# A change to a kernel

A Trainium2 kernel in raw Bass. Each change is traced through the code before it is run; then its result is given, and at the end why.

## The inputs

From the reference program:

~~~python
kernel_name = 'mk_seq_postln_d1_jaxref_r4_5884d6'
~~~

The reference program's inputs, by name, type and shape:

~~~text
L0_attn_x: float32 [4, 2048, 256]
L0_attn_W_in: float32 [256, 1024]
L0_attn_conv_w: float32 [512, 4]
L0_attn_conv_b: float32 [512]
L0_attn_W_x: float32 [512, 48]
L0_attn_W_dt: float32 [16, 512]
L0_attn_b_dt: float32 [512]
L0_attn_A_log: float32 [512, 16]
L0_attn_D: float32 [512]
L0_attn_W_out: float32 [512, 256]
L0_ffn_w_gate: int32 [768, 256]
L0_ffn_w_up: int32 [768, 256]
L0_ffn_w_down: int32 [256, 768]
~~~

## The kernel

This version passes the check below. Parts that the changes do not touch are left out, as marked.

~~~python
from contextlib import ExitStack
import numpy as np
import concourse.bass as bass
from concourse import mybir
F32 = mybir.dt.float32
F32R = mybir.dt.float32r
F16 = mybir.dt.float16
I32 = mybir.dt.int32
ALU = mybir.AluOpType
ACT = mybir.ActivationFunctionType
P = 128
T = 512
TT = T // P
KCONV = 4
# ... lines 15 to 20 stand in the diff
           "o1": (13, 13, 14, 14), "conv1": (14,), "o2": (17, 17, 17, 18), "o3": (18, 18, 18, 18), "conv2": (19,),
           "res0": (20, 20), "res1": (23, 24), "x1t0": (26,), "conv3": (26,), "x1t1": (28,), "res2": (31, 31),
           "gate0": (32, 35), "res3": (32, 33), "gate1": (35, 35), "gate2": (36, 37), "gate3": (38, 38),
           "gate4": (38, 38), "gate5": (39, 39), "up0": (40, 44), "dtb": (42, 42, 43, 43), "up1": (45, 45),
           "up2": (45, 45), "dt0": (45,), "ct": (45,), "up3": (47, 47), "up4": (48, 48), "dt1": (49,),
           "up5": (49, 49), "dt2": (50,), "dt3": (51,), "down0": (53, 53, 53, 53, 53, 54), "xin0": (-9, -9),
# ... lines 27 to 43 left out
UPPER = LOWER = 2
TURN_AT, WEIGH_AT, ADD_AT, BACK_AT = (4, 4, 6, 7), (5, 7), (5, 7), (7, 9)
# ... lines 46 to 60 left out
DIAGONAL = FIRST_CONVS[0]
# ... lines 62 to 91 left out
def state_due(at, i, beat):
    n, off = divmod(beat - at, 4)
    if off:
        return None
    return (i, n) if n >= 0 else (i - 1, n + 16)
# ... lines 97 to 102 left out
def mamba_swiglu(nc, x, x_t, w_in, conv_w, conv_b, w_x, w_dt, b_dt, a_log, d_skip, w_out, w_gate_t, w_up_t,
                 w_down_t, out):
    rows, DM = x.shape
    DI = w_out.shape[0]
    NS = a_log.shape[1]
    R = w_dt.shape[0]
    HID = w_down_t.shape[0]
    SEQ = 2048
    NCH = rows // T
    PER_SEQ = SEQ // T
    KK, DB, HB = DM // P, DI // P, HID // P
    NH = NS * DB
    NUP, NLOW = NS * UPPER, NS * LOWER
    NSUM = (NS - 1) * LOWER
    HALF = UPPER * P
    DP = DB // 2
# ... lines 119 to 123 left out
    assert DB == TT == UPPER + LOWER == 4 and KK == 2 and HB == 6 and NS == 16 and R == 16
    XB, XC = 32, 64
    XD = P
    GROUP = P // KCONV
# ... lines 128 to 131 left out
    b_rows = nc.dram_tensor("b_rows", [2, NS, T], F32, kind="Internal").ap()
    with ExitStack() as ctx:
        def sb(name, shape, dt=F32):
            return ctx.enter_context(nc.sbuf_tensor(name, shape, dt))
        def bank(name):
            return ctx.enter_context(nc.psum_tensor(name, [P, T], F32))
        def sem(name):
            return ctx.enter_context(nc.semaphore(name))
        win_s = sb("win_s", [P, KK, 2 * DI])
        wx_s = sb("wx_s", [P, DB, XD])
        wdt_s = sb("wdt_s", [XD, DI])
# ... lines 143 to 149 stand in the diff
        a_s = sb("a_s", [P, DB, NS])
        diag_d = sb("diag_d", [P, DB, P])
        taps = sb("taps", [P, DB, GROUPS, GROUP])
        ident = sb("ident", [P, P])
        xt_s = sb("xt_s", [P, KK, T])
        xin = sb("xin", [P, DB, HALO + T + HALO])
# ... lines 156 to 163 stand in the diff
        dbu = sb("dbu", [P, DBU, T])
        da_ahead = sb("da_ahead", [P, AHEAD, T])
        h = sb("h", [P, 2, DB, T + SLIDE])
        acc = sb("acc", [P, 2, LOWER, DI])
        gt = sb("gt", [P, GT, DI])
        eye = gt[:, 0, 0:GROUP]
# ... lines 170 to 172 left out
        kb = sb("kb", [P, HB, T])
        xr = sb("xr", [P, 2, TT, DM])
        x1t = sb("x1t", [P, 2, KK, T], F32R)
        stats = sb("stats", [P, 10, TT])
# ... lines 177 to 182 left out
        win_loaded, res_loaded = sem("win_loaded"), sem("res_loaded")
        conv_loaded, w_loaded = sem("conv_loaded"), sem("w_loaded")
        small_loaded = sem("small_loaded")
        ones_set, wdt_zero = sem("ones_set"), sem("wdt_zero")
        ident_zero, ident_ready, tiles_set = sem("ident_zero"), sem("ident_ready"), sem("tiles_set")
        taps_ready, a_exp, a_ready, w_ready = sem("taps_ready"), sem("a_exp"), sem("a_ready"), sem("w_ready")
        da_ready, dbu_ready, h_ready = sem("da_ready"), sem("dbu_ready"), sem("h_ready")
        upper_turned, lower_turned = sem("upper_turned"), sem("lower_turned")
        gt_ready, gt_back, upper_done = sem("gt_ready"), sem("gt_back"), sem("upper_done")
        acc_begun, acc_done = sem("acc_begun"), sem("acc_done")
        first_loaded = [sem(f"first_loaded{m}") for m in range(DB)]
        direct_loaded, direct_ready = sem("direct_loaded"), sem("direct_ready")
        eye_ready, xs_loaded = sem("eye_ready"), sem("xs_loaded")
        xt_loaded, xin_ready = sem("xt_loaded"), sem("xin_ready")
        xin_filled, conv_filled, res_filled, dt_filled = [sem(f"{name}_filled") for name in ("xin", "conv", "res", "dt")]
        res_raw, conv_raw, u_ready, z_ready = sem("res_raw"), sem("conv_raw"), sem("u_ready"), sem("z_ready")
        first_res_ready, first_res_raw = sem("first_res_ready"), sem("first_res_raw")
        first_b_ready, rows_set = sem("first_b_ready"), sem("rows_set")
        xd_ready, ct_ready, dt_abs = sem("xd_ready"), sem("ct_ready"), sem("dt_abs")
        dt_exp, dt_ln = sem("dt_exp"), sem("dt_ln")
        relu_ready = sem("relu_ready")
        delta_ready, du_ready, b_written = sem("delta_ready"), sem("du_ready"), sem("b_written")
        b_loaded = [sem(f"b_loaded{n}") for n in range(2)]
        xr_loaded = [sem(f"xr_loaded{n}") for n in range(2)]
        kp_ready, diag_ready = sem("kp_ready"), sem("diag_ready")
        lower_done, res1_done = sem("lower_done"), sem("res1_done")
        upper_copied, lower_copied = sem("upper_copied"), sem("lower_copied")
        high_cut, high_ready, low_ready = sem("high_cut"), sem("high_ready"), sem("low_ready")
        gate_raw, gate_ready, hid_ready = sem("gate_raw"), sem("gate_ready"), sem("hid_ready")
        res2_done = sem("res2_done")
# ... lines 213 to 218 stand in the diff
        def integers(n):
            flat = (kb[:, KK:KK + 3, :].rearrange("p n t -> p (n t)"), z[:, 1, :, :].rearrange("p m t -> p (m t)"))[n]
            return flat[:, 0:KK * HID].rearrange("p (k n) -> p k n", k=KK)
        def row_of_b(n):
            return acc[:, 0, n, 0:P]
        def high16(k):
            return kb[:, HB - KK + k, :].bitcast(F16)[:, 0:T]
        squares = kb[:, HB - 1, :].bitcast(mybir.dt.bfloat16).rearrange("p (t d) -> p t d", t=TT)
        def xt_place(c):
            return kb[:, 0:KK, :] if isinstance(c, int) and c == 1 else xt_s[:, :, :]
# ... lines 229 to 235 left out
        def fill_bank(name):
            return fill_banks[BANK[name]]
# ... lines 238 to 258 left out
        LAST, LPAR = NCH - 1, (NCH - 1) % 2
        HALFT = T // 2
        NPAIR = HB // 2
        def tail_bank(name):
            return spare[TAIL[name]]
        def wait_tail(eng, name):
            eng.wait_ge(tail_filled, list(TAIL).index(name) + 1)
        def tile(t):
            return slice(t * P, (t + 1) * P)
        def half_of(t):
            return slice(t * HALFT, (t + 1) * HALFT)
        def h_at(c, n):
            return SLIDE - (c % PER_SEQ * (NS // 2) + n // 2)
        def h_times(c, n, m, first, last):
# ... lines 273 to 278 stand in the diff
            for i in range(NCH):
                step(i, i % 2)
        @block.sync
        def _(sp):
            def load_xt(c):
                sp.dma_start(xt_place(c), xt_v[:, :, bass.ds(c * T, T)]).then_inc(xt_loaded, 16)
            def tokens(flat, start):
                return flat[bass.ds(start, T * DM)].rearrange("(t p d) -> p t d", p=P, t=TT)
            def load_x(c, par):
                sp.dma_start(xr[:, par, :, :], tokens(x_flat, c * (T * DM))).then_inc(xr_loaded[par], 16)
            def store(c, par):
                sp.wait_ge(o_ready, TT * (c + 1))
                sp.dma_start(tokens(out_flat, c * (T * DM)), xr[:, par, :, :]).then_inc(out_stored, 16)
            def shift_xin(c, m):
# ... lines 293 to 296 left out
                for k in range(0, KCONV, 2 if isinstance(c, int) and c == 0 else 1):
                    sp.dma_start(tap_rows(c, m, slice(k, P, KCONV)), xin[:, m, k:k + T])\
                        .then_inc(first_loaded[m] if isinstance(c, int) and c == 0 else xs_loaded, 16)
            def write_b(c):
# ... lines 301 to 303 left out
                sp.dma_start(b_rows[c % 2, :, :], xd[XB:XB + NS, :]).then_inc(b_written, 16)
# ... lines 305 to 322 left out
            sp.dma_start(wx_s[:, :, XB:XB + NS], w_x_v[:, :, R:R + NS]).then_inc(small_loaded, 16)
            sp.dma_start(wx_s[:, :, XC:XC + NS], w_x_v[:, :, R + NS:R + 2 * NS]).then_inc(small_loaded, 16)
            sp.wait_ge(wdt_zero, 1)
            sp.dma_start(wdt_s[0:R, :], w_dt).then_inc(small_loaded, 16)
            sp.dma_start(wdt_s[R:R + 1, :], b_dt.rearrange("(a n) -> a n", a=1)).then_inc(small_loaded, 16)
            sp.dma_start(a_s[:, :, :], a_log.rearrange("(m p) n -> p m n", p=P)).then_inc(small_loaded, 16)
            sp.dma_start(d_s[:, :], d_skip).then_inc(small_loaded, 16)
            for m in FIRST_CONVS[1:]:
                shift_xin(0, m)
# ... lines 332 to 338 stand in the diff
            spread_b(0, 1)
            load_x(0, 0)
            load_x(1, 1)
            def sp_order(i):
                order = [(PIECE * DB * (p - 1), "b", p, i) for p in range(2, NB)]
                order += [(STORE_AT, "store", 0, i - 2), (STORE_AT + 6, "load x", 0, i)]
                if i + 1 < NCH:
                    order += [(NH - PIECE * DB + PIECE * DB * p, "next b", p, i) for p in range(2)]
                    order.append((max(READ_AT["dtb"], PIECE * DB * (NB - 2) + 1 - NH), "write b", 0, i + 1))
                if i + 2 < NCH:
                    order.append((max(FILL_AT["xin3"][-1], FILL_AT["res3"][-1], READ_AT[FIRST_RES[-1]] if i == 0 else 0) + 1, "xt", 0, i + 2))
                for c in range(i + 1, min(i + 3, NCH)):
                    for m in range(DB):
                        at = max(read_at(c, f"xin{m}") - 1, fill_at(c, f"conv{m - 1}")[-1] + 1 if m else -NH)
                        if 0 <= at + NH * (c - i - 1) < NH:
                            order.append((at + NH * (c - i - 1), "xin", m, c))
# ... lines 355 to 378 left out
            for t in range(TT):
                sp.wait_ge(o_ready, TT * (NCH - 1) + t + 1)
                sp.dma_start(out[(NCH - 1) * T + t * P:(NCH - 1) * T + (t + 1) * P, :], xr[:, (NCH - 1) % 2, t, :])\
                    .then_inc(out_stored, 16)
            sp.wait_ge(xt_loaded, 16 * NCH)
            sp.wait_ge(out_stored, 16 * (NCH - 1) + 16 * TT)
            sp.wait_ge(b_written, 16 * NCH)
        @block.tensor
        def _(pe):
# ... lines 388 to 420 left out
            def in_proj(c, name, m, k):
# ... lines 422 to 424 left out
                mm = nc.tensor.matmul(front_bank(c, name)[:, :], win_s[:, k, m * P:(m + 1) * P], xt_place(c)[:, k, :],
                                      start=(k == 0), stop=(k == KK - 1))
                if k == KK - 1:
                    mm.then_inc(filled(c, name)[0], 1)
            def conv(c, name, m):
# ... lines 430 to 436 left out
                for g in range(GROUPS):
                    mm = nc.tensor.matmul(front_bank(c, name)[g * GROUP:(g + 1) * GROUP, :], taps[:, m, g, :],
                                          tap_rows(c, m, slice(0, P))[:, g, :], start=True, stop=True)
                mm.then_inc(conv_filled, 1)
            def direct_conv():
# ... lines 442 to 444 left out
                for k in range(KCONV):
                    mm = nc.tensor.matmul(front_bank(0, f"conv{DIAGONAL}")[:, :], direct_d[:, k, :], xin[:, DIAGONAL, k:k + T],
                                          start=(k == 0), stop=(k == KCONV - 1))
                mm.then_inc(conv_filled, 1)
            def dt_b(c, par, part):
                m = FIRST_CONVS[part] if c == 0 else part
                if c == 0:
                    pe.wait_ge(conv_raw, part + 1)
# ... lines 453 to 456 left out
                mm = nc.tensor.matmul(front_bank(c, "dtb")[0:XD, :], wx_s[:, m, :], u[:, par, m, :],
                                      start=(part == 0), stop=(part == DB - 1))
                if part == DB - 1:
                    mm.then_inc(dt_filled, 1)
            def turn_c(c):
                pe.wait_ge(xd_ready, 2 * c + 2)
                wait_bank(c, "ct")
                for t in range(TT):
                    mm = nc.tensor.transpose(front_bank(c, "ct")[:, t * NS:(t + 1) * NS],
                                             xd[XC:XC + NS, t * P:(t + 1) * P], ident[XC:XC + NS, XC:XC + NS])
                mm.then_inc(dt_filled, 1)
# ... lines 468 to 472 left out
            def turn_sum(c, name, par, pair):
# ... lines 474 to 477 left out
                for k in range(2):
                    for t in range(LOWER):
                        m = 2 * pair + k
                        mm = turn_onto(fill_bank(name)[:, k * HALF + t * P:k * HALF + (t + 1) * P],
                                       acc[:, par, t, m * P:(m + 1) * P], k == 1 and t == LOWER - 1)
                mm.then_inc(kp_ready, 1)
            def turn_onto(dst, block, last):
                return nc.tensor.matmul(dst, lhsT=block, rhs=ident[:, :], is_transpose=True, start=False, stop=last,
                                        skip_group_check=True)
# ... lines 487 to 489 left out
            def out_proj(c, name, t, m):
                pe.wait_ge(upper_done if t < UPPER else lower_done, c * DP + m // 2 + 1)
                if m == 0:
                    wait_bank(c, name)
                mm = nc.tensor.matmul(fill_bank(name)[:, 0:DM], kb[:, m, t * P:(t + 1) * P], wout_s[:, m, :],
                                      start=(m == 0), stop=(m == DB - 1))
                if m == DB - 1:
                    mm.then_inc(kp_ready, 1)
            def turn_x1(c, name, par, k):
                wait_bank(c, name)
                for t in range(TT):
                    pe.wait_ge(x1_ready, c * TT + t + 1)
                    mm = nc.tensor.transpose(fill_bank(name)[:, t * P:(t + 1) * P],
                                             xr[:, par, t, k * P:(k + 1) * P], ident[:, :])
                mm.then_inc(kp_ready, 1)
            def hidden(c, name, w, n, k):
# ... lines 506 to 510 left out
                for half in range(2):
                    mm = nc.tensor.matmul(fill_bank(name)[:, :], w[:, k, n * P:(n + 1) * P], x1t[:, half, k, :],
                                          start=(k == 0 and half == 0), stop=(k == KK - 1 and half == 1))
                if k == KK - 1:
                    mm.then_inc(kp_ready, 1)
            def down(c, name, t, n):
                if t == 0:
# ... lines 518 to 524 stand in the diff
            def first_res(name, m, k):
                if k == 0:
                    wait_bank(0, f"first{m}")
                mm = nc.tensor.matmul(fill_bank(name)[:, :], win_s[:, k, (DB + m) * P:(DB + m + 1) * P],
                                      xt_place(0)[:, k, :], start=(k == 0), stop=(k == KK - 1))
                if k == KK - 1:
                    mm.then_inc(first_res_ready, 1)
            def fill_front(c, name, part):
                kind, n, par = name.rstrip("0123456789"), int(name[-1]) if name[-1].isdigit() else 0, c % 2
                if kind == "xin":
                    in_proj(c, name, n, part)
                elif kind == "res":
                    in_proj(c, name, DB + n, part)
                elif kind == "conv":
                    conv(c, name, n)
                elif kind == "dtb":
                    dt_b(c, par, part)
# ... lines 542 to 574 left out
            def turn(bank, i, n, t):
                for m in range(DB):
                    mm = nc.tensor.transpose(bank[:, m * P:(m + 1) * P], h_times(i, n, m, t * P, (t + 1) * P), ident[:, :])
                return mm
            def turn_upper(i, n, k):
                pe.wait_ge(h_ready, i * NH + (n + 1) * DB)
                after(pe, gt_ready, i * NUP + n * UPPER + k)
                turn(ht_upper, i, n, k).then_inc(upper_turned, 1)
            def turn_lower(i, n, k):
                pe.wait_ge(h_ready, i * NH + (n + 1) * DB)
                before = n * LOWER + k - 1
                if 0 <= before < LOWER:
                    pe.wait_ge(acc_begun, i * LOWER + before + 1)
                else:
                    after(pe, acc_done, i * NSUM + max(before - LOWER + 1, 0))
                turn(ht_lower, i, n, UPPER + k).then_inc(lower_turned, 1)
            def turn_back(i, par, n, k):
                if n == 0 and k == 0:
                    after(pe, upper_copied, i * DP)
                pe.wait_ge(gt_ready, i * NUP + n * UPPER + k + 1)
                for m in range(DB):
                    mm = nc.tensor.matmul(y_upper[m // 2][:, (m % 2) * HALF + k * P:(m % 2) * HALF + (k + 1) * P],
                                          lhsT=gt[:, (n * UPPER + k) % GT, m * P:(m + 1) * P], rhs=ident[:, :],
                                          is_transpose=True, start=(n == 0 and k == 0 and m % 2 == 0),
                                          stop=(n == NS - 1 and k == UPPER - 1 and m % 2 == 1),
                                          skip_group_check=True)
                mm.then_inc(gt_back, 1)
# ... lines 602 to 642 left out
            turn_c(0)
            for m in range(2, DB):
                dt_proj(0, f"dt{m}", m)
            pe.wait_ge(xd_ready, 2)
            pe.wait_ge(delta_ready, 1)
            pe.wait_ge(res_loaded, 16)
# ... lines 649 to 674 stand in the diff
                for m in range(DB):
                    mm = nc.tensor.matmul(tail_bank(name)[:, 0:DM], kb[:, m, tile(t)], wout_s[:, m, :],
                                          start=(m == 0), stop=(m == DB - 1))
                mm.then_inc(tail_filled, 1)
            def tail_turn_x1(name, half):
                pe.wait_ge(x1_ready, LAST * TT + 2 * half + 2)
                for k in range(KK):
                    for t in range(2):
                        mm = nc.tensor.transpose(tail_bank(name)[:, tile(2 * k + t)],
                                                 xr[:, LPAR, 2 * half + t, tile(k)], ident[:, :])
                mm.then_inc(tail_filled, 1)
            def tail_hidden(name, w, half, pair):
                pe.wait_ge(high_ready, LAST * KK + half + 1)
                pe.wait_ge(low_ready, LAST * KK + half + 1)
                for j in range(2):
                    for k in range(KK):
                        for part in range(2):
                            mm = nc.tensor.matmul(tail_bank(name)[:, half_of(j)], w[:, k, tile(2 * pair + j)],
                                                  x1t[:, part, k, half_of(half)], start=(k == 0 and part == 0),
# ... lines 694 to 703 stand in the diff
            for name in TAIL:
                kind, n = name[0], int(name[1])
                pair = int(name[3]) if kind in "gu" else 0
                if kind == "y":
                    tail_turn_y(name, n - 2)
                elif kind == "o":
                    if n == 1:
                        pe.wait_ge(gt_ready, NCH * NUP)
                    elif n == 2:
                        pe.wait_ge(acc_done, NCH * NSUM)
# ... lines 714 to 716 left out
                elif kind == "d":
                    pe.wait_ge(gate_raw, LAST * HB + (3, 3, 4, 4)[n])
                    pe.wait_ge(hid_ready, LAST * HB + (3, 3, 4, 4)[n])
                    tail_down(name, n)
                elif n == 0:
                    pe.wait_ge(res1_done, LAST * TT + min(2 + pair * 2, TT))
                    tail_hidden(name, wg_s if kind == "g" else wu_s, n, pair)
                else:
                    if pair:
                        pe.wait_ge(gate_raw, LAST * HB + pair)
                        pe.wait_ge(hid_ready, LAST * HB + pair)
                    tail_hidden(name, wg_s if kind == "g" else wu_s, n, pair)
        @block.scalar
        def _(act):
            def copy(dst, src):
                return nc.scalar.activation(dst, src, ACT.Copy)
            def front(c, par, beat):
                if beat == halo_at(c):
                    start = T + (HALO if c % PER_SEQ == 0 else 0)
                    after(act, xin_ready, c * (DB + 1))
                    copy(xin[:, :, 0:HALO], xin[:, :, start:start + HALO]).then_inc(xin_ready, 1)
# ... lines 738 to 742 left out
            def read_front(c, par, names):
                for name in names:
# ... lines 745 to 747 left out
                    if name[:3] == "xin":
                        act.wait_ge(xin_ready, c * (DB + 1) + 1)
                        copy(xin[:, m, HALO:HALO + T], b[:, :]).then_inc(xin_ready, 1)
                    elif name[:3] == "res":
                        if isinstance(c, int) and c == 1 and m == 0:
                            act.wait_ge(w_ready, 6)
                        after(act, lower_done, (c - 2) * DP + m // 2 + 1)
                        copy(z[:, par, m, :], b[:, :]).then_inc(res_raw, 1)
# ... lines 756 to 774 left out
            def soft_exp(c, par, m):
                act.wait_ge(dt_abs, c * DB + m + 1)
                nc.scalar.activation(delta[:, par, m, :], delta[:, par, m, :], ACT.Exp, scale=-1.0).then_inc(dt_exp, 1)
# ... lines 778 to 786 left out
            def silu_g(c, half):
                blocks = slice(half * HB // 2, (half + 1) * HB // 2)
                act.wait_ge(gate_raw, c * HB + (half + 1) * HB // 2)
                nc.scalar.activation(kb[:, blocks, :], kb[:, blocks, :], ACT.Silu).then_inc(gate_ready, 1)
            def minus_mean(c, which):
                act.wait_ge((res1_done, res2_done)[which], (c + which + 1) * TT)
                after(act, nmr_ready[which], c)
                nc.scalar.activation(neg_mean[:, which, :], row_sum[:, which, :], ACT.Copy, scale=-1.0 / DM)\
                    .then_inc(mean_ready[which], 1)
            def square(c, par, which, t):
                act.wait_ge(mean_ready[which], c + 1)
                nc.scalar.activation(squares[:, t, :], xr[:, par, t, :], ACT.Square, bias=neg_mean[:, which, t:t + 1],
                                     accum_out=sq[:, which, t:t + 1]).then_inc(sq_done[which], 1)
            def reciprocal_std(c, which):
                after(act, (x1_ready, o_ready)[which], TT * c)
                act.wait_ge(sq_done[which], TT * (c + 1))
                nc.scalar.activation(rstd[:, which, :], sq[:, which, :], ACT.Ln, bias=eps_s[:, 0:1], scale=1.0 / DM)\
                    .then_inc(rstd_step[which], 1)
                act.wait_ge(rstd_step[which], 2 * c + 1)
# ... lines 806 to 819 stand in the diff
                for pair in tiles_due("y upper", beat):
                    act.wait_ge(res2_done, TT * (c + 1))
                    act.wait_ge(gt_back, (c + 1) * NUP)
                    copy_y(pair, slice(0, HALF), y_upper[pair]).then_inc(upper_copied, 1)
                for name in due(K_FILLS, beat):
                    n = int(name[-1])
                    b = fill_bank(name)
                    if name[:2] == "yt":
                        act.wait_ge(kp_ready, c * NK + K_AT[name] + 1)
                        copy_y(n, slice(HALF, T), b).then_inc(lower_copied, 1)
                    elif name[:3] == "x1t":
                        act.wait_ge(kp_ready, c * NK + K_AT[name] + 1)
                        copy(high16(n), b[:, :]).then_inc(high_cut, 1)
                    elif name[:4] == "gate":
                        act.wait_ge(kp_ready, c * NK + K_AT[name] + 1)
                        nc.scalar.activation(kb[:, n, :], b[:, :], ACT.Copy, scale=W_SCALE)\
                            .then_inc(gate_raw, 1)
                for k in tiles_due("x1 cut", beat):
                    act.wait_ge(high_cut, c * KK + k + 1)
                    copy(x1t[:, 0, k, :], high16(k)).then_inc(high_ready, 1)
                norms(c, par, beat)
            def tail_std(which, t):
                after(act, (x1_ready, o_ready)[which], LAST * TT)
                act.wait_ge(mean_ready[which], LAST + t + 1)
                nc.scalar.activation(h[:, which, t, 0:DM], xr[:, LPAR, t, :], ACT.Square, bias=neg_mean[:, which, t:t + 1],
                                     accum_out=sq[:, which, t:t + 1]).then_inc(sq_done[which], 1)
                act.wait_ge(sq_done[which], TT * LAST + t + 1)
                nc.scalar.activation(rstd[:, which, t:t + 1], sq[:, which, t:t + 1], ACT.Ln, bias=eps_s[:, 0:1],
                                     scale=1.0 / DM).then_inc(rstd_step[which], 1)
                act.wait_ge(rstd_step[which], 2 * (LAST + t) + 1)
                nc.scalar.activation(rstd[:, which, t:t + 1], rstd[:, which, t:t + 1], ACT.Exp, scale=-0.5)\
                    .then_inc(rstd_step[which], 1)
            def tail_cut(half):
                wait_tail(act, f"x{half}")
                copy(tail_high(half), tail_bank(f"x{half}").rearrange("p (k t) -> p k t", k=KK)).then_inc(high_cut, 1)
                act.wait_ge(high_cut, LAST * KK + half + 1)
                copy(x1t[:, 0, :, half_of(half)], tail_high(half)).then_inc(high_ready, 1)
            def tail_gate(half, pair):
                name = f"g{half} {pair}"
                wait_tail(act, name)
# ... lines 860 to 865 stand in the diff
                for which in range(2):
                    for t in rows_due("square", which, beat):
                        square(c, par, which, t)
                for which in tiles_due("rstd", beat):
                    reciprocal_std(c, which)
            def exp(i, par, beat):
# ... lines 872 to 875 left out
                if slot is None:
                    dst, used = da[beat % 2], beat - 2
                    while ahead(used) is not None:
                        used -= 2
                else:
                    dst = da_ahead[:, slot, :]
                    window = SILUS.index(beat - slot - 1)
                    used = (SILUS[window - 1] - (0 if window else NH)) + 1 + slot
                after(act, h_ready, i * NH + used + 1)
                nc.scalar.activation(dst[:, :], delta[:, par, m, :], ACT.Exp, scale=a_s[:, m, n:n + 1])\
                    .then_inc(da_ready, 1)
            def weigh(i, par, n, k):
                if n == 0:
                    act.wait_ge(ct_ready, i + 1)
                act.wait_ge(upper_turned, i * NUP + n * UPPER + k + 1)
# ... lines 891 to 913 left out
            copy(xin[:, :, 0:HALO], xin[:, :, T:T + HALO]).then_inc(xin_ready, 1)
            read_front(0, 0, ["xin0"])
            for m in FIRST_CONVS[1:]:
                act.wait_ge(xin_ready, m + 2)
                for k in range(1, KCONV, 2):
                    act.dma_start(tap_rows(0, m, slice(k, P, KCONV)), xin[:, m, k:k + T]).then_inc(first_loaded[m], 16)
# ... lines 920 to 933 left out
            def between(i, par, at):
# ... lines 935 to 939 left out
                if first:
                    for part in [n for n, cast_at in enumerate(CAST_AT) if cast_at == at]:
                        cast(*divmod(part, 3))
                    for m, name in enumerate(FIRST_RES):
                        if READ_AT[name] == at:
                            act.wait_ge(first_res_ready, m + 1)
                            copy(z[:, 0, m, :], fill_bank(name)[:, :]).then_inc(first_res_raw, 1)
# ... lines 947 to 966 left out
            def step(i, par):
                first = i == 0
                for beat in range(NH):
# ... lines 970 to 976 left out
            for beat in range(NH):
                sums(NCH, NCH % 2, beat, False, True)
            for beat in range(NH):
                for slot in SLOTS:
                    norms(NCH - 2, NCH % 2, NH + beat + slot)
            tail_std(0, 0)
            tail_std(0, 1)
            tail_cut(0)
            tail_std(0, 2)
            tail_std(0, 3)
            nc.scalar.preload_act_table_set(SILU_SET)
# ... lines 988 to 996 stand in the diff
        @block.gpsimd
        def _(pool):
            nc.gpsimd.memset(ident[:, :], 0.0).then_inc(ident_zero, 1)
            pool.wait_ge(ident_zero, 1)
            nc.gpsimd.affine_select(out=ident[:, :], in_=ident[:, :], compare_op=ALU.not_equal, fill=1.0, base=0,
# ... lines 1002 to 1004 left out
            for m in range(DB):
                nc.gpsimd.tensor_scalar(diag_d[:, m, :], ident[:, :], d_s[:, m:m + 1], None, ALU.mult).then_inc(diag_ready, 1)
            def times_b(i, par, beat):
# ... lines 1008 to 1013 left out
                used = beat - DBU if beat >= DBU else max(b for b in range(NH) if b % DBU == beat) - NH
                after(pool, h_ready, i * NH + max(used, HELD.get(beat, used)) + 1)
                nc.gpsimd.tensor_tensor(dbu[:, beat % DBU, :], du[:, par, m, :],
                                        brep[:, n // PIECE % 2, n % PIECE, :], ALU.mult).then_inc(dbu_ready, 1)
# ... lines 1018 to 1037 left out
            def times_z(c, par, k):
# ... lines 1039 to 1043 left out
                blocks, times = slice(k % DP * 2, k % DP * 2 + 2), slice(0, HALF) if k < DP else slice(HALF, T)
                nc.gpsimd.tensor_tensor(kb[:, blocks, times], kb[:, blocks, times], z[:, par, blocks, times], ALU.mult)\
                    .then_inc(upper_done if k < DP else lower_done, 1)
            def step(i, par):
                first, last = [isinstance(i, int) and i == c for c in (0, NCH - 1)]
                for beat in range(NH):
# ... lines 1050 to 1052 left out
                    for which in [] if isinstance(i, int) and i < 2 else tiles_due("shift", NH + beat):
                        shift(i - 2, which)
                    for which in range(2):
                        for t in [] if first else rows_due("norm", which, beat):
                            normalise(i - 1, 1 - par, which, t)
                        for t in [] if isinstance(i, int) and i < 2 else rows_due("norm", which, NH + beat):
                            normalise(i - 2, par, which, t)
                    for k in [] if first else tiles_due("times z", beat):
                        times_z(i - 1, 1 - par, k)
                    for m in [] if last else tiles_due("add u", beat):
                        positive_part(i + 1, 1 - par, m)
                    for m in [] if last else tiles_due("times u", beat):
                        times_u(i + 1, 1 - par, m)
            steps(step)
            for beat in range(NH):
                for which in tiles_due("shift", NH + beat):
                    shift(NCH - 2, which)
# ... lines 1070 to 1081 stand in the diff
            def back(c, par, beat):
                for name in due(K_FILLS, beat):
                    n, m = K_AT[name], int(name[-1])
                    if name[:2] == "up":
                        dve.wait_ge(gate_ready, 2 * c + m // (HB // 2) + 1)
                        dve.wait_ge(kp_ready, c * NK + n + 1)
                        nc.vector.scalar_tensor_tensor(out=kb[:, m, :], in0=fill_bank(name)[:, :], scalar=W_SCALE,
                                                       in1=kb[:, m, :], op0=ALU.mult, op1=ALU.mult)\
                            .then_inc(hid_ready, 1)
# ... lines 1091 to 1096 left out
                for k in tiles_due("x1 low", beat):
                    dve.wait_ge(high_cut, c * KK + k + 1)
                    nc.vector.tensor_tensor(x1t[:, 1, k, :], fill_bank(f"x1t{k}")[:, :], high16(k), ALU.subtract)\
                        .then_inc(low_ready, 1)
            def tail_y(t):
                if t == 0:
                    dve.wait_ge(z_ready, NCH)
                    dve.wait_ge(gt_back, NCH * NUP)
                if t < UPPER:
                    for j, y in enumerate(y_upper):
                        blocks = slice(2 * j, 2 * j + 2)
                        mul = nc.vector.tensor_tensor(kb[:, blocks, tile(t)], y.rearrange("p (m t) -> p m t", m=2)[:, :, tile(t)],
# ... lines 1109 to 1116 stand in the diff
                if which:
                    dve.wait_ge(x1_ready, LAST * TT + t + 1)
                elif t == 0:
                    dve.wait_ge(xr_loaded[LPAR], 8 * (LAST - LPAR) + 16)
# ... lines 1121 to 1127 stand in the diff
                dve.wait_ge((res1_done, res2_done)[which], (LAST + which) * TT + t + 1)
                nc.vector.tensor_scalar(neg_mean[:, which, t:t + 1], row_sum[:, which, t:t + 1], -1.0 / DM, None, ALU.mult)\
                    .then_inc(mean_ready[which], 1)
            def tail_norm(which, t):
                dve.wait_ge(mean_ready[which], LAST + t + 1)
                dve.wait_ge(rstd_step[which], 2 * (LAST + t + 1))
                nc.vector.tensor_scalar(xr[:, LPAR, t, :], xr[:, LPAR, t, :], neg_mean[:, which, t:t + 1],
                                        rstd[:, which, t:t + 1], ALU.add, ALU.mult)\
                    .then_inc((x1_ready, o_ready)[which], 1)
            def tail_low(half):
                dve.wait_ge(high_cut, LAST * KK + half + 1)
                nc.vector.tensor_tensor(x1t[:, 1, :, half_of(half)],
                                        tail_bank(f"x{half}").rearrange("p (k t) -> p k t", k=KK), tail_high(half),
                                        ALU.subtract).then_inc(low_ready, 1)
            def tail_hid(half, pair):
                name = f"u{half} {pair}"
                hid = kb[:, 2 * pair:2 * pair + 2, half_of(half)]
                dve.wait_ge(gate_raw, LAST * HB + half * NPAIR + pair + 1)
                wait_tail(dve, name)
# ... lines 1147 to 1152 stand in the diff
                dve.wait_ge(da_ready, i * NH + beat + 1)
                dve.wait_ge(dbu_ready, i * NH + beat + 1)
                after(dve, lower_turned, i * NLOW + (n - 1) * LOWER)
                begins = i % PER_SEQ == 0
                if not begins:
                    dve.wait_ge(h_ready, (i - 1) * NH + beat + 1)
                nc.vector.tensor_tensor_scan(h_times(i, n, m, 0, T), da[beat % 2][:, :] if slot is None
                                             else da_ahead[:, slot, :], dbu[:, beat % DBU, :],
                                             0.0 if begins else h_end(i - 1, n, m),
                                             ALU.mult, ALU.add).then_inc(h_ready, 1)
            def sum_states(i, par, n, k):
                if n == 0:
                    return
                dve.wait_ge(lower_turned, i * NLOW + n * LOWER + k + 1)
                if n == 1:
                    dve.wait_ge(acc_begun, i * LOWER + k + 1)
                else:
                    dve.wait_ge(acc_done, i * NSUM + (n - 2) * LOWER + k + 1)
                nc.vector.scalar_tensor_tensor(out=acc[:, par, k, :], in0=ht_lower[:, :],
                                               scalar=ct[:, par, UPPER + k, n:n + 1], in1=acc[:, par, k, :],
                                               op0=ALU.mult, op1=ALU.add).then_inc(acc_done, 1)
# ... lines 1174 to 1183 left out
            nc.vector.memset(wx_s[:, :, XC + NS:XD], 0.0).then_inc(tiles_set, 1)
# ... lines 1185 to 1191 left out
            nc.vector.memset(row_sum[:, :, :], 0.0).then_inc(res2_done, TT)
            dve.wait_ge(res2_done, TT)
# ... lines 1194 to 1196 left out
            nc.vector.tensor_reduce(eye[:, :], ident[:, :].rearrange("p (j k) -> p j k", k=KCONV), mybir.AxisListType.X,
                                    ALU.add).then_inc(eye_ready, 1)
# ... lines 1199 to 1210 left out
            for k in range(KCONV):
                nc.vector.tensor_scalar(direct_d[:, k, :].rearrange("p (g j) -> p g j", g=GROUPS),
                                        ident[:, :].rearrange("p (j g) -> p g j", g=GROUPS),
                                        direct_w[:, k:k + 1], None, ALU.mult).then_inc(direct_ready, 1)
            first_xin(2)
            first_xin(3)
            for n in range(PIECE):
                nc.vector.tensor_copy(row_of_b(n), ident[:, XB + n:XB + n + 1].broadcast_to([P, P])).then_inc(rows_set, 1)
            def first_u(m):
                d = delta[:, 0, m, :]
                dve.wait_ge(dt_ln, m + 1)
                nc.vector.scalar_tensor_tensor(out=d, in0=front_bank(0, f"dt{m}")[:, :], scalar=0.0, in1=d,
                                               op0=ALU.max, op1=ALU.add).then_inc(delta_ready, 1)
                dve.wait_ge(delta_ready, m + 1)
                dve.wait_ge(conv_raw, FIRST_CONVS.index(m) + 1)
                nc.vector.tensor_tensor(du[:, 0, m, :], d, u[:, 0, m, :], ALU.mult).then_inc(du_ready, 1)
            dve.wait_ge(a_exp, 1)
            nc.vector.tensor_scalar(a_s[:, :, :], a_s[:, :, :], -1.0, None, ALU.mult).then_inc(a_ready, 1)
# ... lines 1229 to 1306 left out
~~~

## The check

Each version is built for the chip and then run in the instruction-level simulator with its race detector on. The run must end, and the outputs must be finite and agree with the reference within bounds. A version can fail by a data race, a semaphore race, a deadlock, NaN or inf, wrong values, a read of memory that it has not written, or a refusal by the build. The simulator fills memory that was never written with NaN and refuses most reads of bytes that still belong to an earlier tile. The race detector takes semaphore waits and drains, with what follows from them, as order. Queue order serves between TensorE's matmuls and transposes, except in the row-tile case below; on another engine it does not order a compute instruction's write after an earlier compute instruction's read, whatever the distance. It also counts as data races, when nothing orders them, two engines on one PSUM bank and 32-partition quadrant, reads included; two matmuls from different row tiles of one tiling mode into one bank and quadrant; and two Pool instructions in which different Q7 cores both read or both write the same 16 partitions, the cores being counted from each operand's start partition. A wait on an engine's compute instruction covers its earlier compute instructions. Most reads of SBUF or PSUM bytes last written under another tensor's name are refused, padding included.

## Change 1, to the kernel above

~~~diff
--- before.py
+++ after.py
@@ -15,6 +15,7 @@
 HALO = KCONV - 1
 LN_EPS = 1e-5
 W_SCALE = 1.0 / 127.0
+HIGH_BITS = -(1 << 13)
 EXP_SET = "natural_log_exp_and_others"
 SILU_SET = "silu_and_others"
 FILL_AT = {"xin2": (2, 2), "xin3": (5, 7), "yt0": (6,), "yt1": (9,), "conv0": (10,), "o0": (10, 10, 13, 13),
@@ -143,7 +144,7 @@
         wout_s = sb("wout_s", [P, DB, DM])
         wg_s = sb("wg_s", [P, KK, HID], F32R)
         wu_s = sb("wu_s", [P, KK, HID], F32R)
-        wd_s = sb("wd_s", [P, HB, DM])
+        wd_s = sb("wd_s", [P, HB, DM], F32R)
         consts = sb("consts", [P, 2 * DB + 2])
         convb_s, d_s = consts[:, 0:DB], consts[:, DB:2 * DB]
         ones_row, eps_s = consts[:, 2 * DB:2 * DB + 1], consts[:, 2 * DB + 1:2 * DB + 2]
@@ -156,8 +157,13 @@
         xs = sb("xs", [P, GROUPS, T])
         u = sb("u", [P, 2, DB, T])
         z = sb("z", [P, 2, DB, T])
+        hid_parts = []
+        at = nc.sbuf_base
         delta = sb("delta", [P, 2, DB, T])
+        hid_parts.append(nc.alloc_sbuf_tensor_at("hid_high_part", [P, HB, T], F32R, offset=at))
+        at = nc.sbuf_base
         du = sb("du", [P, 2, DB, T])
+        hid_parts.append(nc.alloc_sbuf_tensor_at("hid_low_part", [P, HB, T], F32R, offset=at))
         xd = sb("xd", [XD, T])
         ct = sb("ct", [P, 2, TT, NS])
         brep = sb("brep", [P, 2, PIECE, T])
@@ -213,6 +219,9 @@
         mean_ready, sq_done = [[sem(f"{name}{n}") for n in range(2)] for name in ("mean_ready", "sq_done")]
         rstd_step, nmr_ready = [[sem(f"{name}{n}") for n in range(2)] for name in ("rstd_step", "nmr_ready")]
         tail_filled, y_tile = sem("tail_filled"), sem("y_tile")
+        skip_ready, hid_cut = sem("skip_ready"), sem("hid_cut")
+        hid_low, hid_low_last = sem("hid_low"), sem("hid_low_last")
+        hid_high, y_skipped = sem("hid_high"), sem("y_skipped")
         x1_ready = sem("x1_ready")
         o_ready, out_stored = sem("o_ready"), sem("out_stored")
         block = ctx.enter_context(nc.Block())
@@ -273,6 +282,10 @@
             return h[:, n % 2, m, h_at(c, n) + first:h_at(c, n) + last]
         def h_end(c, n, m):
             return h_times(c, n, m, T - 1, T)
+        def tail_skip(t):
+            return u[:, 1 - LPAR, :, tile(t)]
+        def hid_cut_place(blocks, times):
+            return z.rearrange("p two m t -> p (two m) t")[:, blocks, times]
         def tail_high(t):
             return h[:, 0, t, HALFT:T].bitcast(F16).rearrange("p (k t) -> p k t", k=KK)
         def steps(step):
@@ -332,7 +345,8 @@
             sp.wait_ge(xt_loaded, 16)
             load_xt(1)
             sp.dma_start(wout_s[:, :, :], w_out.rearrange("(m p) n -> p m n", p=P)).then_inc(w_loaded, 16)
-            for tile, w in ((integers(0), w_gate_t), (integers(1), w_up_t), (wd_s[:, :, :], w_down_t)):
+            for tile, w in ((integers(0), w_gate_t), (integers(1), w_up_t), (kb[:, 0:2, :].rearrange("p n (two t) -> p (n two) t", two=2), w_down_t[0:4 * P, :]),
+                            (kb[:, HB - 1, :].rearrange("p (two t) -> p two t", two=2), w_down_t[4 * P:6 * P, :])):
                 sp.dma_start(tile.bitcast(I32), w.rearrange("(k p) n -> p k n", p=P)).then_inc(w_loaded, 16)
             write_b(0)
             sp.wait_ge(b_written, 16)
@@ -518,7 +532,7 @@
                     pe.wait_ge(hid_ready, c * HB + n + 1)
                 if n == 0:
                     wait_bank(c, name)
-                mm = nc.tensor.matmul(fill_bank(name)[:, 0:DM], kb[:, n, t * P:(t + 1) * P], wd_s[:, n, :],
+                mm = nc.tensor.matmul(fill_bank(name)[:, 0:DM], kb[:, n, t * P:(t + 1) * P], wd_s[:, n, :].bitcast(F32),
                                       start=(n == 0), stop=(n == HB - 1))
                 if n == HB - 1:
                     mm.then_inc(kp_ready, 1)
@@ -649,26 +663,21 @@
             def step(i, par):
                 first, last = [isinstance(i, int) and i == c for c in (0, NCH - 1)]
                 if isinstance(i, int) and i == 1:
-                    pe.wait_ge(w_loaded, 16 * 4)
+                    pe.wait_ge(w_loaded, 16 * 5)
                     pe.wait_ge(w_ready, WEIGHT_PARTS)
                 for beat in range(NH):
                     turns(i, par, beat, first, False)
                     fill(i, beat)
             steps(step)
-            def tail_skip(name, k):
-                for m in range(DB):
-                    nc.tensor.matmul(tail_bank(name)[:, tile(m)], diag_d[:, m, :], u[:, LPAR, m, tile(UPPER + k)],
-                                     start=(m == 0), stop=False, skip_group_check=True)
             for beat in range(NH):
-                if state_due(BACK_AT[1], NCH, beat) == (LAST, NS - 1):
-                    pe.wait_ge(h_ready, NCH * NH)
-                    for k in range(LOWER):
-                        tail_skip(f"y{UPPER + k}", k)
                 turns(NCH, NCH % 2, beat, False, True)
+            def turn_tail(dst, src, m):
+                return nc.tensor.matmul(dst, src, ident[:, :], is_transpose=True, start=(m == 0), stop=(m == DB - 1),
+                                        skip_group_check=True)
             def tail_turn_y(name, k):
                 pe.wait_ge(acc_done, NCH * NSUM - (LOWER - 1 - k))
                 for m in range(DB):
-                    mm = turn_onto(tail_bank(name)[:, tile(m)], acc[:, LPAR, k, tile(m)], m == DB - 1)
+                    mm = turn_tail(tail_bank(name)[:, tile(m)], acc[:, LPAR, k, tile(m)], m)
                 mm.then_inc(tail_filled, 1)
             def tail_out(name, t):
                 pe.wait_ge(y_tile, t + 1)
@@ -694,10 +703,17 @@
                                                   stop=(k == KK - 1 and part == 1))
                 mm.then_inc(tail_filled, 1)
             def tail_down(name, t):
-                pe.wait_ge(hid_ready, LAST * HB + NPAIR * (t // 2 + 1))
+                half = t // 2
                 for n in range(HB):
-                    mm = nc.tensor.matmul(tail_bank(name)[:, 0:DM], kb[:, n, tile(t)], wd_s[:, n, :],
-                                          start=(n == 0), stop=(n == HB - 1))
+                    if t % 2 == 0 and n % 2 == 0:
+                        pe.wait_ge(hid_high, half * NPAIR + n // 2 + 1)
+                        if half and n == HB - 2:
+                            pe.wait_ge(hid_low_last, 1)
+                        else:
+                            pe.wait_ge(hid_low, half * NPAIR + n // 2 + 1)
+                    for part in range(2):
+                        mm = nc.tensor.matmul(tail_bank(name)[:, 0:DM], hid_parts[part][:, n, tile(t)], wd_s[:, n, :],
+                                              start=(n == 0 and part == 0), stop=(n == HB - 1 and part == 1))
                 mm.then_inc(tail_filled, 1)
             pe.wait_ge(h_ready, NCH * NH)
             pe.wait_ge(res2_done, NCH * TT)
@@ -806,14 +822,13 @@
                 nc.scalar.activation(rstd[:, which, :], rstd[:, which, :], ACT.Exp, scale=-0.5).then_inc(rstd_step[which], 1)
             def cast(n, k):
                 if n == 0 and k == 0:
-                    act.wait_ge(w_loaded, 16 * 4)
+                    act.wait_ge(w_loaded, 16 * 5)
                 if n < 2:
                     third = slice(k * (HID // 3), (k + 1) * (HID // 3))
                     copy((wg_s, wu_s)[n][:, :, third], integers(n)[:, :, third].bitcast(I32)).then_inc(w_ready, 1)
                 else:
                     third = slice(2 * k, 2 * k + 2)
-                    nc.scalar.activation(wd_s[:, third, :], wd_s[:, third, :].bitcast(I32), ACT.Copy, scale=W_SCALE)\
-                        .then_inc(w_ready, 1)
+                    copy(wd_s[:, third, :].rearrange("p n t -> p (n t)"), kb[:, (0, 1, HB - 1)[k], :].bitcast(I32)).then_inc(w_ready, 1)
             def copy_y(pair, times, y):
                 return copy(kb[:, 2 * pair:2 * pair + 2, times], y.rearrange("p (m t) -> p m t", m=2))
             def back(c, par, beat):
@@ -860,6 +875,10 @@
                 nc.scalar.activation(kb[:, 2 * pair:2 * pair + 2, half_of(half)],
                                      tail_bank(name).rearrange("p (n t) -> p n t", n=2), ACT.Silu, scale=W_SCALE)\
                     .then_inc(gate_raw, 1)
+            def tail_high_hid(half, pair):
+                blocks = slice(2 * pair, 2 * pair + 2)
+                act.wait_ge(hid_cut, half * NPAIR + pair + 1)
+                copy(hid_parts[0][:, blocks, half_of(half)], hid_cut_place(blocks, half_of(half))).then_inc(hid_high, 1)
             def norms(c, par, beat):
                 for which in tiles_due("mean", beat):
                     minus_mean(c, which)
@@ -988,9 +1007,16 @@
             tail_gate(0, 0)
             tail_cut(1)
             tail_gate(0, 1)
+            tail_high_hid(0, 0)
             tail_gate(0, 2)
-            for pair in range(NPAIR):
-                tail_gate(1, pair)
+            tail_high_hid(0, 1)
+            tail_gate(1, 0)
+            tail_high_hid(0, 2)
+            tail_gate(1, 1)
+            tail_high_hid(1, 0)
+            tail_gate(1, 2)
+            tail_high_hid(1, 1)
+            tail_high_hid(1, 2)
             nc.scalar.preload_act_table_set(EXP_SET)
             for t in range(TT):
                 tail_std(1, t)
@@ -1070,12 +1096,24 @@
                 for which in range(2):
                     for t in rows_due("norm", which, NH + beat):
                         normalise(NCH - 2, NCH % 2, which, t)
+            pool.wait_ge(dbu_ready, NCH * NH)
+            for m in range(DB):
+                nc.gpsimd.tensor_scalar(u[:, 1 - LPAR, m, UPPER * P:T], u[:, LPAR, m, UPPER * P:T], d_s[:, m:m + 1], None,
+                                        ALU.mult).then_inc(skip_ready, 1)
+            def hid_rest(half, pair):
+                blocks = slice(2 * pair, 2 * pair + 2)
+                pool.wait_ge(hid_cut, half * NPAIR + pair + 1)
+                nc.gpsimd.tensor_tensor(hid_parts[1][:, blocks, half_of(half)], kb[:, blocks, half_of(half)],
+                                        hid_cut_place(blocks, half_of(half)), ALU.subtract).then_inc(hid_low, 1)
+            for half in range(2):
+                for pair in range(NPAIR - half):
+                    hid_rest(half, pair)
         @block.vector
         def _(dve):
             def residual(c, par, name, which):
                 n, t = K_AT[name], int(name[-1])
                 dve.wait_ge(kp_ready, c * NK + n + 1)
-                nc.vector.scalar_tensor_tensor(out=xr[:, par, t, :], in0=fill_bank(name)[:, 0:DM], scalar=1.0,
+                nc.vector.scalar_tensor_tensor(out=xr[:, par, t, :], in0=fill_bank(name)[:, 0:DM], scalar=(1.0, W_SCALE)[which],
                                                in1=xr[:, par, t, :], op0=ALU.mult, op1=ALU.add,
                                                accum_out=row_sum[:, which, t:t + 1])\
                     .then_inc((res1_done, res2_done)[which], 1)
@@ -1109,8 +1147,12 @@
                                                       z[:, LPAR, blocks, tile(t)], ALU.mult)
                 else:
                     wait_tail(dve, f"y{t}")
-                    mul = nc.vector.tensor_tensor(kb[:, 0:DB, tile(t)], tail_bank(f"y{t}").rearrange("p (m t) -> p m t", m=DB),
-                                                  z[:, LPAR, :, tile(t)], ALU.mult)
+                    if t == UPPER:
+                        dve.wait_ge(skip_ready, DB)
+                    nc.vector.tensor_tensor(kb[:, 0:DB, tile(t)], tail_bank(f"y{t}").rearrange("p (m t) -> p m t", m=DB),
+                                            tail_skip(t), ALU.add).then_inc(y_skipped, 1)
+                    dve.wait_ge(y_skipped, t - UPPER + 1)
+                    mul = nc.vector.tensor_tensor(kb[:, 0:DB, tile(t)], kb[:, 0:DB, tile(t)], z[:, LPAR, :, tile(t)], ALU.mult)
                 mul.then_inc(y_tile, 1)
             def tail_residual(which, t):
                 name = f"{'od'[which]}{t}"
@@ -1121,7 +1163,7 @@
                 if t == 0:
                     dve.wait_ge(nmr_ready[which], LAST)
                 wait_tail(dve, name)
-                nc.vector.scalar_tensor_tensor(out=xr[:, LPAR, t, :], in0=tail_bank(name)[:, 0:DM], scalar=1.0,
+                nc.vector.scalar_tensor_tensor(out=xr[:, LPAR, t, :], in0=tail_bank(name)[:, 0:DM], scalar=(1.0, W_SCALE)[which],
                                                in1=xr[:, LPAR, t, :], op0=ALU.mult, op1=ALU.add,
                                                accum_out=row_sum[:, which, t:t + 1])\
                     .then_inc((res1_done, res2_done)[which], 1)
@@ -1147,6 +1189,14 @@
                 nc.vector.scalar_tensor_tensor(out=hid, in0=tail_bank(name).rearrange("p (n t) -> p n t", n=2),
                                                scalar=W_SCALE, in1=hid, op0=ALU.mult, op1=ALU.mult)\
                     .then_inc(hid_ready, 1)
+                blocks = slice(2 * pair, 2 * pair + 2)
+                high = hid_cut_place(blocks, half_of(half))
+                dve.wait_ge(hid_ready, LAST * HB + half * NPAIR + pair + 1)
+                nc.vector.tensor_scalar(high.bitcast(I32), hid.bitcast(I32), HIGH_BITS, None, ALU.bitwise_and).then_inc(hid_cut, 1)
+                if half and pair == NPAIR - 1:
+                    dve.wait_ge(hid_cut, TT // 2 * NPAIR)
+                    nc.vector.tensor_tensor(hid_parts[1][:, blocks, half_of(half)], hid, high, ALU.subtract)\
+                        .then_inc(hid_low_last, 1)
             def scan(i, beat):
                 n, m = beat // DB, beat % DB
                 slot = ahead(beat)
~~~

### Trace

1. Hunks in order.
- `HIGH_BITS` is added.
- `wd_s` becomes F32R.
- `hid_high_part` and `hid_low_part` are placed at the addresses of `delta` and `du`.
- Six semaphores are added.
- `tail_skip(t)` is a view of `u[:, 1 - LPAR]`, and `hid_cut_place` is a view of `z`.
- The w_down load moves from `wd_s` to `kb[:, 0:2, :]` and `kb[:, HB - 1, :]`, as two DMAs.
- `down` reads `wd_s` bitcast to F32.
- The PE waits for `w_loaded` at 80. The PE skip matmuls are removed, and `turn_tail` and a two-part `tail_down` are added.
- `cast` reads `kb`, unscaled.
- ACT gains `tail_high_hid`. Pool gains the skip product and `hid_rest`.
- DVE residuals scale by `W_SCALE`, `tail_y` adds the skip, and `tail_hid` cuts the high bits.

2. Placement of the overlays. `delta` and `du` hold 2*4*512*4 = 16384 bytes per partition each. A part holds 6*512*4 = 12288, so it stays inside. Each part is written under its own name (ACT, Pool, DVE) before `tail_down` reads it: half 0 has pairs 0 to 2 and half 1 has pairs 0 to 2, covering blocks 0..5 and columns 0..511. How `nc.sbuf_base` aligns is not printed.

3. Could the last `exp` still read `delta` while ACT writes the high part? `tail_high_hid` waits for `hid_cut`, a DVE increment that follows every scan, and each scan did `dve.wait_ge(da_ready, i * NH + beat + 1)`. That wait covers the reads of `delta`. For `du`, Pool holds `pool.wait_ge(dbu_ready, NCH * NH)`, and the DVE scans waited for `dbu_ready` before `hid_low_last`.

4. The cut writes `z` blocks 0..5. With half 0, pair 2, the columns are 0..255 of blocks 4,5. If `LPAR` is 1 these are gates that `tail_y` read for tiles 0 and 1. The gate matmul needs `x1_ready`, which follows out projection, which follows `pe.wait_ge(y_tile, t + 1)`. Half 1 writes columns 256..511 only after the same chain for tiles 2 and 3. The DVE order closes through semaphores.

5. `w_loaded` count: wout 16, gate 16, up 16, down 16 + 16 = 80. Both waits read `16 * 5`, so the count agrees.

6. Shape of the new loads. `w_down_t[0:4 * P, :]` gives [P, 4, 256]. The destination is `kb[:, 0:2, :]`, 2*512 = 1024 columns, viewed as four rows of 256. The remaining two k rows fill `kb[:, 5, :]`, 512 columns. In `cast`, k = 0, 1, 2 takes blocks 0, 1, 5 into `wd_s` rows 0-1, 2-3, 4-5. The mapping is right.

7. Who else owns those `kb` bytes at that time? `integers(0)` is `kb[:, KK:KK + 3, :]`, blocks 2, 3, 4, so it is disjoint. But `xt_place(c)` says `return kb[:, 0:KK, :] if isinstance(c, int) and c == 1 else xt_s[:, :, :]`. KK is 2, so chunk 1's transposed input lives in `kb[:, 0:2, :]`: exactly the 1024 columns the w_down DMA now fills.

8. Is the w_down DMA ordered against that? The SP stream is printed as follows.
- `sp.wait_ge(xt_loaded, 16)`, which is met by chunk 0's load alone.
- `load_xt(1)`, which writes `kb[:, 0:2, :]` and increments `xt_loaded` to 32.
- The wout DMA, then the loop over the gate, up and two down DMAs.

There is no wait between `load_xt(1)` and the third loop DMA. Both write the same bytes on one queue. The Trainium skill's DMA page says that two DMAs through the same engine are not ordered in their writes, and that only a completion semaphore orders them. So two unordered writes reach every word of `kb` blocks 0 and 1.

9. Could the readers close it? Chunk 1's `in_proj` reads `xt_place(c)[:, k, :]` with c = 1 in step 0, because the fronts of i + 1 run during step i. The fill table for chunk 1 puts xin2 at beat 5. ACT's `cast` reads the same bytes as int32 weights after `w_loaded` reaches 80. One location cannot hold both contents: whichever lands second, one reader gets the other's data. A wait inside a left-out reader cannot order the two writes, since both are issued in adjacent printed SP lines. Before the change w_down went straight to `wd_s`, so blocks 0 and 1 held only chunk 1's input in this stretch.

10. Remaining places. In `turn_tail`, `start=(m == 0)` clears the bank's bits and m = 1..3 overwrite columns with clear bits; each transpose writes its own 128 columns, so dropping the skip matmuls leaves no missing start. In `tail_y`, the add writes `kb`, `y_skipped` is awaited at 1 then 2, and the multiply then reads it; `skip_ready` at 4 covers Pool's four products. Pool's write to `u[:, 1 - LPAR]` follows chunk NCH - 2's normalisation, whose chain passes that chunk's PE reads; its exact waits are in lines left out.

11. Operand legality. The Pool instructions touch only SBUF. The `bitwise_and` runs on I32 views on DVE. The last `tail_down` matmul pairs F32R with F32R. `W_SCALE` on residual which = 1 replaces the scale formerly in `cast`, and the kept low part keeps precision.

12. Weighing. The collision of `load_xt(1)` with the w_down load in `kb[:, 0:2, :]` holds on every schedule and comes in the prologue, before any tail code runs. Wrong numbers would follow too, but the two DMA writes that nothing orders are met first. The forecast is a data race on `kb` between those two sync-queue DMAs.

Verdict before the run: it fails with a data race (chance of passing: 4 in 100).

### Result

The version failed with a data race.

~~~text
RaceCondition: Single-core race (core 0)
WRITE(kb) without proper synchronization with prior op WRITE(kb) that updates xt_loaded to 32, but this WRITE only waited on xt_loaded >= 16. Both are SDMA packets (numbered per (queue, engine) ring, over the whole run, in the order their producers registered them): prior is packets on HWDGE queue of SP (qSPDynamicHW) engines 0,1,2,3,4,5,6,7,8,9,10,11,12,13,14,15 (#18 on engine 0); current is packets on HWDGE queue of SP (qSPDynamicHW) engines 0,1,2,3,4,5,6,7,8,9,10,11,12,13,14,15 (#22 on engine 0): same ring (engine 0), but no packet from #18 up to (not including) #22 carries DMB or WB, and a [cut]
Prior Instruction I-77 :  SP DMACopy wait:S[xt_loaded]>=16 out=[dt.float32@kb_set:[[3072, 128], [512, 2], [1, 512]]] in=[dt.float32@x_t_set+512:[[8192, 128], [1048576, 2], [1, 512]]] queue=qSPDynamicHW mode=Copy oob_is_err=True cce_op=AluOpType.bypass single_packet=False ant_dge_precooked=True  update:S[xt_loaded]+=16
Current Instruction I-81 :  SP DMACopy out=[dt.int32@kb_set:[[3072, 128], [256, 4], [1, 256]]] in=[dt.int32@w_down_t_set:[[256, 128], [32768, 4], [1, 256]]] queue=qSPDynamicHW mode=Copy oob_is_err=True cce_op=AluOpType.bypass single_packet=False ant_dge_precooked=True  update:S[w_loaded]+=16
~~~

## Trying a fix

Step 7 of the trace finds this fault and step 8 its missing order: I-77 is `load_xt(1)`, which takes `xt_loaded` to 32, and I-81 is the first w_down load into `kb[:, 0:2, :]`, whose producer covers only `xt_loaded` 16. The message is cut after the packet numbers. Blocks 2 and 3 become free after the gate casts, so the load belongs there.

~~~diff
--- before.py
+++ after.py
@@ -346,5 +346,5 @@
             load_xt(1)
             sp.dma_start(wout_s[:, :, :], w_out.rearrange("(m p) n -> p m n", p=P)).then_inc(w_loaded, 16)
-            for tile, w in ((integers(0), w_gate_t), (integers(1), w_up_t), (kb[:, 0:2, :].rearrange("p n (two t) -> p (n two) t", two=2), w_down_t[0:4 * P, :]),
+            for tile, w in ((integers(0), w_gate_t), (integers(1), w_up_t),
                             (kb[:, HB - 1, :].rearrange("p (two t) -> p two t", two=2), w_down_t[4 * P:6 * P, :])):
                 sp.dma_start(tile.bitcast(I32), w.rearrange("(k p) n -> p k n", p=P)).then_inc(w_loaded, 16)
@@ -823,11 +823,17 @@
             def cast(n, k):
                 if n == 0 and k == 0:
+                    act.wait_ge(w_loaded, 16 * 4)
+                if n == 2 and k == 0:
                     act.wait_ge(w_loaded, 16 * 5)
                 if n < 2:
                     third = slice(k * (HID // 3), (k + 1) * (HID // 3))
                     copy((wg_s, wu_s)[n][:, :, third], integers(n)[:, :, third].bitcast(I32)).then_inc(w_ready, 1)
+                    if n == 0 and k == 2:
+                        act.wait_ge(w_ready, 3)
+                        act.dma_start(kb[:, KK:KK + 2, :].rearrange("p n (two t) -> p (n two) t", two=2).bitcast(I32),
+                                      w_down_t[0:4 * P, :].rearrange("(k p) n -> p k n", p=P)).then_inc(w_loaded, 16)
                 else:
                     third = slice(2 * k, 2 * k + 2)
-                    copy(wd_s[:, third, :].rearrange("p n t -> p (n t)"), kb[:, (0, 1, HB - 1)[k], :].bitcast(I32)).then_inc(w_ready, 1)
+                    copy(wd_s[:, third, :].rearrange("p n t -> p (n t)"), kb[:, (KK, KK + 1, HB - 1)[k], :].bitcast(I32)).then_inc(w_ready, 1)
             def copy_y(pair, times, y):
                 return copy(kb[:, 2 * pair:2 * pair + 2, times], y.rearrange("p (m t) -> p m t", m=2))
~~~

Chunk 1's input keeps blocks 0 and 1. ACT issues the larger w_down load after `w_ready` 3, when the gate integers in blocks 2 and 3 have been read. The first cast waits for four loads, 64, and the w_down cast for five, 80, so no wait needs its own successor. The casts likely run in part order, since `CAST_AT` is left out. The main remaining risk is a tail fault that this race hid. Chance of passing: 71 in 100.

The patched version passed the check.

The run confirms that the race on `kb` is gone; the patched version was not run on a chip. The patch cures the fault: the four-row load and chunk 1's input no longer share bytes. It gives up issuing that load in the SP prologue, since ACT issues it after the gate casts. That blocks 2 and 3 are idle then, and that the casts keep part order, rested on left-out lines.

## Why change 1 failed

The rule is the message's and the Trainium skill's DMA page's: writes of two DMAs through one engine are not ordered, and the completion semaphore is what orders them. Before the change w_down went straight to `wd_s`, and the gate integers start at block KK, so no weight load touched chunk 1's place.

A chip would be harmed too: the order of landing is open, and since chunk 1's input and the weights share the bytes, in either order one is lost unless read before the other lands (not run).

The trace in hindsight. The forecast was right. Steps 7 and 8 decided it, and both hold. Step 9 goes too far in saying that one reader gets the other's data whichever write lands second: if the first contents are read before the second write lands, both readers are served. No printed wait ensures that. Step 10's account of `turn_tail` holds: by the PSUM page a 1- or 2-byte transpose never accumulates, but these are fp32, so the clear bits do matter. Step 2 left `nc.sbuf_base` alignment open, and step 10 left Pool's write to `u[:, 1 - LPAR]` on left-out lines; the patched version keeps both, so in the simulator they raised nothing.

To carry over. When a DMA's destination moves into a buffer used as scratch, list every view of that buffer, including helpers that pick a place by chunk number, and require, where the first DMA is on the sync queue, that a wait, direct or through other waits, puts its completion before a second DMA that writes the same bytes is issued, even on one queue. Require as well that the first contents have been read by then.
